# A change to a kernel

A Trainium2 kernel in Tile for eight cores. Each change is traced through the code before it is run; then its result is given, and at the end why.

## The inputs

From the reference program:

~~~python
kernel_name = 'mk_adj_resnorm_d4_adj_128_a78b43'
~~~

The reference program's inputs, by name, type and shape, before any split over the cores:

~~~text
x: bfloat16 [32, 512, 128]
adj: bfloat16 [512, 512]
L0_gnn_q: bfloat16 [128, 128]
L0_gnn_k: bfloat16 [128, 128]
L0_gnn_v: bfloat16 [128, 128]
L1_gnn_Wi: bfloat16 [128, 128]
L1_gnn_bi: bfloat16 [128]
L1_gnn_We: bfloat16 [256, 1]
L1_gnn_be: bfloat16 [1]
L1_gnn_Wn: bfloat16 [256, 128]
L1_gnn_bn: bfloat16 [128]
L1_gnn_Wm: bfloat16 [256, 128]
L1_gnn_bm: bfloat16 [128]
L2_gnn_weight: bfloat16 [3, 1, 128, 128]
L2_gnn_bias: bfloat16 [1, 1, 128]
L3_gnn_w3_w: bfloat16 [128, 256]
L3_gnn_w3_b: bfloat16 [128]
L3_gnn_u3_w: bfloat16 [128, 128]
L3_gnn_u3_b: bfloat16 [128]
L3_gnn_w4_w: bfloat16 [128, 256]
L3_gnn_w4_b: bfloat16 [128]
L3_gnn_w5_w: bfloat16 [128, 256]
L3_gnn_w5_b: bfloat16 [128]
L3_gnn_u5_w: bfloat16 [128, 128]
L3_gnn_u5_b: bfloat16 [128]
~~~

## The kernel

This version passes the check below.

~~~python
import math
from concourse import mybir
from concourse.libnrt import PhysicalAddress, get_dma_mask_from_physical, logical_to_physical_core_id
from concourse.masks import make_identity
ALU = mybir.AluOpType
ACT = mybir.ActivationFunctionType
F32 = mybir.dt.float32
F16 = mybir.dt.float16
BF16 = mybir.dt.bfloat16
NB = 4
P = 128
C = 4
N = 512
EPS = 1e-5
SKEW = 3
def input_shard_spec():
    return {"x": (("core_a", "core_b", "hbm"), None, None)}
def kernel(tc, ins, outs):
    nc = tc.nc
    out = outs[0]
    import contextlib
    with contextlib.ExitStack() as ctx:
        const = ctx.enter_context(tc.sbuf_pool(name="const", bufs=1))
        keep = ctx.enter_context(tc.sbuf_pool(name="keep", bufs=1))
        work = ctx.enter_context(tc.sbuf_pool(name="work", bufs=1))
        psum = ctx.enter_context(tc.psum_pool(name="psum", bufs=1))
        def psB(dtype=F32, b=3):
            return psum.tile([P, 512], dtype, name=f"psB{b}", tag=f"B{b}", bufs=2)
        idb = const.tile([P, P], BF16, name="idb")
        make_identity(nc, idb[:])
        idh = const.tile([P, P], F16, name="idh")
        nc.vector.tensor_copy(idh[:], idb[:])
        ones = const.tile([P, P], F16, name="ones")
        nc.vector.memset(ones[:], 1.0)
        neghalf = const.tile([P, 4], F32, name="neghalf")
        nc.vector.memset(neghalf[:], -0.5)
        sel = const.tile([P, P], BF16, name="sel")
        nc.gpsimd.memset(sel[:], 0.0)
        nc.gpsimd.memset(sel[0:1], 1.0)
        def load(name, src, shape, eng):
            t = const.tile(shape, BF16, name=name)
            eng.dma_start(out=t[:], in_=src)
            return t
        def load_x(b, eng):
            t = keep.tile([P, C, P], BF16, name=f"xb{b}")
            eng.dma_start(out=t[:], in_=ins["x"][b].rearrange("(p c) d -> p c d", c=C))
            return t
        xb = [None] * NB
        q_s = load("q_s", ins["L0_gnn_q"][:, :], [P, P], nc.sync)
        k_s = load("k_s", ins["L0_gnn_k"][:, :], [P, P], nc.scalar)
        xb[0] = load_x(0, nc.sync)
        xb[1] = load_x(1, nc.scalar)
        v_s = load("v_s", ins["L0_gnn_v"][:, :], [P, P], nc.scalar)
        adjb = load("adjb", ins["adj"][:, :].rearrange("(p c) m -> p c m", c=C), [P, C, N], nc.sync)
        xb[2] = load_x(2, nc.sync)
        xb[3] = load_x(3, nc.sync)
        bias_b = const.tile([P, 8], BF16, name="bias_b")
        cols = ["L1_gnn_bi", "L1_gnn_bn", "L3_gnn_w3_b", "L3_gnn_u3_b", "L3_gnn_w4_b", "L3_gnn_w5_b", "L3_gnn_u5_b"]
        def load_col(i):
            nc.sync.dma_start(out=bias_b[:, i : i + 1], in_=ins[cols[i]][:].unsqueeze(1))
        Wi = load("Wi", ins["L1_gnn_Wi"][:, :], [P, P], nc.sync)
        load_col(0)
        nc.sync.dma_start(out=bias_b[:, 7:8], in_=ins["L1_gnn_be"][:].partition_broadcast(P))
        We = load("We", ins["L1_gnn_We"][:, :].rearrange("(t p) o -> p (t o)", p=P), [P, 2], nc.sync)
        Wn = load("Wn", ins["L1_gnn_Wn"][:, :].rearrange("(t p) o -> p t o", p=P), [P, 2, P], nc.sync)
        load_col(1)
        Wm = load("Wm", ins["L1_gnn_Wm"][:, :].rearrange("(t p) o -> p t o", p=P), [P, 2, P], nc.sync)
        bm = const.tile([P, P], BF16, name="bm")
        nc.sync.dma_start(out=bm[:], in_=ins["L1_gnn_bm"][:].partition_broadcast(P))
        W2 = load("W2", ins["L2_gnn_weight"][:, :, :, :].rearrange("k a c d -> c (k a) d"), [P, 3, P], nc.sync)
        b2 = const.tile([P, P], BF16, name="b2")
        nc.sync.dma_start(
            out=b2[:], in_=ins["L2_gnn_bias"][:, :, :].rearrange("a b d -> (a b d)").partition_broadcast(P)
        )
        w3 = load("w3", ins["L3_gnn_w3_w"][:, :], [P, 256], nc.sync)
        w4 = load("w4", ins["L3_gnn_w4_w"][:, :], [P, 256], nc.sync)
        w5 = load("w5", ins["L3_gnn_w5_w"][:, :], [P, 256], nc.sync)
        u3 = load("u3", ins["L3_gnn_u3_w"][:, :], [P, P], nc.sync)
        u5 = load("u5", ins["L3_gnn_u5_w"][:, :], [P, P], nc.sync)
        for i in range(2, 7):
            load_col(i)
        def transpose_to(dst, src, ident, dt):
            ps = psB(dt)
            nc.tensor.transpose(ps[:, 0:P], src, ident)
            nc.vector.tensor_copy(dst, ps[:, 0:P])
        qT = const.tile([P, P], BF16, name="qT")
        kT = const.tile([P, P], BF16, name="kT")
        M = const.tile([P, P], F16, name="M")
        adjT = const.tile([P, C, N], BF16, name="adjT")
        hm = const.tile([P, C, N], F16, name="hm")
        We_rep = const.tile([P, P], BF16, name="We_rep")
        bf = const.tile([P, 8], F32, name="bf")
        bi, bn, be = bf[:, 0:1], bf[:, 1:2], bf[:, 7:8]
        b1 = const.tile([P, 2], F32, name="b1")
        bm1 = const.tile([P, P], F32, name="bm1")
        deg = const.tile([P, C], F32, name="deg")
        dv = const.tile([P, C], F32, name="dv")
        dg = const.tile([P, C, P], F16, name="dg")
        AhT = const.tile([P, C, N], F16, name="AhT")
        WA = const.tile([P, P], F16, name="WA")
        WB = const.tile([P, P], F16, name="WB")
        WC = const.tile([P, P], F16, name="WC")
        tw = const.tile([P, P], F32, name="tw")
        tw2 = const.tile([P, P], F32, name="tw2")
        G3 = const.tile([P, 3, P], F16, name="G3")
        u3T = const.tile([P, P], BF16, name="u3T")
        u5T = const.tile([P, P], BF16, name="u5T")
        b_zr = const.tile([P, 4], F32, name="b_zr")
        def prep_qk():
            transpose_to(qT[:], q_s[:], idb[:], BF16)
            transpose_to(kT[:], k_s[:], idb[:], BF16)
            ps = psB()
            nc.tensor.matmul(ps[:, 0:P], lhsT=qT[:], rhs=kT[:], start=True, stop=True)
            nc.vector.tensor_scalar(M[:], ps[:, 0:P], 1.0 / (8.0 * math.sqrt(128.0)), None, ALU.mult)
        def prep_adj():
            for m in range(C):
                ps = psB(BF16)
                for c in range(C):
                    nc.tensor.transpose(ps[:, c * P : (c + 1) * P], adjb[:, c, m::4], idb[:])
                nc.vector.tensor_copy(adjT[:, m, :], ps[:])
        def prep_rest():
            nc.vector.tensor_copy(bf[:, 0:1], bias_b[:, 0:1])
            nc.vector.tensor_copy(bf[:, 7:8], bias_b[:, 7:8])
            nc.vector.tensor_copy(bf[:, 1:2], bias_b[:, 1:2])
            nc.vector.tensor_scalar(b1[:], bf[:, 0:2], 1.0, None, ALU.add)
            nc.vector.tensor_copy(We_rep[:], We[:, 1:2].to_broadcast([P, P]))
            yield
            nc.gpsimd.tensor_scalar(hm[:], adjT[:], 0.0, 0.005, ALU.is_equal, ALU.mult)
            nc.gpsimd.tensor_tensor(hm[:], hm[:], adjT[:], ALU.add)
            nc.vector.tensor_scalar(hm[:], hm[:], 0.5, None, ALU.mult)
            ps = psB()
            nc.tensor.matmul(ps[:, 0:P], lhsT=ones[:], rhs=Wm[:, 0], start=True, stop=True)
            nc.vector.tensor_sub(bm1[:], bm[:], ps[:, 0:P])
            yield
            ps = psB()
            for c in range(C):
                for m in range(C):
                    nc.tensor.matmul(
                        ps[:, c : c + 1], lhsT=adjT[:, m, c * P : (c + 1) * P], rhs=ones[:, 0:1],
                        start=m == 0, stop=m == C - 1,
                    )
            nc.vector.tensor_copy(deg[:], ps[:, 0:C])
            nc.gpsimd.tensor_tensor(dv[:], deg[:], neghalf[:], ALU.pow)
            yield
            for c in range(C):
                nc.vector.tensor_scalar(dg[:, c], idh[:], dv[:, c : c + 1], None, ALU.mult)
            ps = psB()
            nc.tensor.matmul(ps[:], lhsT=ones[:], rhs=dg[:].rearrange("p c d -> p (c d)"), start=True, stop=True)
            for m in range(C):
                nc.vector.scalar_tensor_tensor(AhT[:, m], adjT[:, m], dv[:, m : m + 1], ps[:], ALU.mult, ALU.mult)
                yield
            nc.gpsimd.tensor_tensor(tw[:], W2[:, 0], W2[:, 1], ALU.add)
            nc.gpsimd.tensor_tensor(WA[:], tw[:], W2[:, 2], ALU.add)
            nc.gpsimd.tensor_scalar(tw2[:], W2[:, 2], -4.0, None, ALU.mult)
            nc.gpsimd.tensor_tensor(WB[:], tw2[:], W2[:, 1], ALU.subtract)
            nc.gpsimd.tensor_scalar(WC[:], W2[:, 2], 2.0, None, ALU.mult)
            yield
            for i, w in enumerate((w3, w4, w5)):
                ps = psB()
                nc.tensor.matmul(ps[:, 0:P], lhsT=w[:, 0:P], rhs=idb[:], start=True, stop=False)
                nc.tensor.matmul(ps[:, 0:P], lhsT=w[:, P : 2 * P], rhs=idb[:], start=False, stop=True)
                nc.vector.tensor_copy(G3[:, i], ps[:, 0:P])
                yield
            transpose_to(u3T[:], u3[:], idb[:], BF16)
            transpose_to(u5T[:], u5[:], idb[:], BF16)
            nc.vector.tensor_copy(bf[:, 2:7], bias_b[:, 2:7])
            nc.vector.tensor_add(b_zr[:, 0:1], bf[:, 2:3], bf[:, 3:4])
            nc.vector.tensor_add(b_zr[:, 1:2], bf[:, 4:5], bf[:, 3:4])
            nc.vector.tensor_add(b_zr[:, 2:3], bf[:, 5:6], bf[:, 6:7])
            yield
        def ck(t, c):
            return t[:, c * P : (c + 1) * P]
        def copy_a(dst, src):
            nc.scalar.activation(dst, src, ACT.Copy)
        def layer_norm(b, s, dst):
            st = work.tile([P, C, 6], F32, name=f"st{b}")
            mv = work.tile([P, C, 2], F32, name=f"mv{b}")
            for c in range(C):
                nc.vector.bn_stats(st[:, c], s[:, c])
            for c in range(C):
                nc.vector.bn_aggr(mv[:, c], st[:, c])
            yield
            ve = work.tile([P, C], F32, name=f"ve{b}")
            rs = work.tile([P, C], F32, name=f"rs{b}")
            nc.gpsimd.tensor_scalar(ve[:], mv[:, :, 1], EPS, None, ALU.add)
            nc.gpsimd.tensor_tensor(rs[:], ve[:], neghalf[:], ALU.pow)
            yield
            for c in range(C):
                nc.vector.tensor_scalar(dst[:, c], s[:, c], mv[:, c, 0:1], rs[:, c : c + 1], ALU.subtract, ALU.mult)
            yield
        def to_feature(b, dst, src, ident=None, dt=F16):
            ps = psB(dt, b)
            for c in range(C):
                nc.tensor.transpose(ck(ps, c), src[:, c], (ident or idh)[:])
            nc.vector.tensor_copy(dst[:], ps[:])
        def elu_plus_1(b, dst, ps, bias, bias_plus_1):
            u = work.tile([P, N], F16, name=f"elu_u{b}", tag=f"d{b}")
            nc.vector.tensor_scalar(u[:], ps[:], bias, 0.0, ALU.add, ALU.min)
            e = work.tile([P, N], F16, name=f"elu_e{b}", tag=f"b{b}")
            nc.scalar.activation(e[:], u[:], ACT.Exp)
            nc.vector.scalar_tensor_tensor(dst[:], ps[:], bias_plus_1, e[:], ALU.add, ALU.max)
        def weighted(b, pairs, src):
            halves = []
            for h in range(2):
                ps = psB(F32, b).rearrange("p (c f) -> p c f", c=2)
                for j in range(2):
                    for m in range(C):
                        nc.tensor.matmul(
                            ps[:, j, 0:129], lhsT=ck(pairs[:, m], 2 * h + j), rhs=src[:, m], start=m == 0, stop=m == C - 1
                        )
                halves.append(ps)
            return halves
        fin = keep.tile([P, NB, C, P], BF16, name="fin")
        def batch(b):
            xT = work.tile([P, N], BF16, name=f"xT{b}", tag=f"a{b}")
            to_feature(b, xT, xb[b], idb, BF16)
            if b == 0:
                prep_qk()
            yield
            YT = work.tile([P, N], F16, name=f"YT{b}", tag=f"b{b}")
            ps = psB(F32, b)
            nc.tensor.matmul(ps[:], lhsT=M[:], rhs=xT[:], start=True, stop=True)
            copy_a(YT[:], ps[:])
            yield
            th = work.tile([P, C, N], F16, name=f"th{b}", tag=f"T{b}")
            if b == 0:
                prep_adj()
            for m in range(C):
                ps = psB(F32, b)
                nc.tensor.matmul(ps[:], lhsT=ck(xT, m), rhs=YT[:], start=True, stop=True)
                nc.scalar.activation(th[:, m], ps[:], ACT.Tanh)
            yield
            xv = work.tile([P, C, 129], F16, name=f"xv{b}", tag=f"p{b}")
            nc.gpsimd.memset(xv[:, :, 128:129], 1.0)
            ps = psB(F32, b)
            for c in range(C):
                nc.tensor.matmul(ck(ps, c), lhsT=ck(xT, c), rhs=v_s[:], start=True, stop=True)
            copy_a(xv[:, :, 0:P], ps[:].rearrange("p (c d) -> p c d", c=C))
            yield
            E = work.tile([P, C, N], F16, name=f"E{b}")
            nc.scalar.activation(E[:], th[:], ACT.Exp, scale=8.0)
            nc.vector.tensor_mul(E[:], E[:], adjT[:])
            yield
            halves = weighted(b, E, xv)
            rec = work.tile([P, C], F32, name=f"rec{b}")
            s = work.tile([P, C, P], F32, name=f"s{b}")
            for h, ps in enumerate(halves):
                nc.vector.reciprocal(rec[:, 2 * h : 2 * h + 2], ps[:, :, 128])
                for j in range(2):
                    c = 2 * h + j
                    nc.vector.scalar_tensor_tensor(
                        s[:, c], ps[:, j, 0:P], rec[:, c : c + 1], xb[b][:, c], ALU.mult, ALU.add
                    )
            yield
            x1 = work.tile([P, C, P], F16, name=f"x1_{b}")
            yield from layer_norm(b, s, x1)
            x1T = work.tile([P, N], F16, name=f"x1T{b}", tag=f"a{b}")
            to_feature(b, x1T, x1)
            x1b = work.tile([P, C, P], F32, name=f"x1b{b}")
            nc.gpsimd.tensor_tensor(x1b[:], x1[:], bm1[:].unsqueeze(1).to_broadcast([P, C, P]), ALU.add)
            yield
            xhT = work.tile([P, N], F16, name=f"xhT{b}", tag=f"c{b}")
            ps = psB(F32, b)
            nc.tensor.matmul(ps[:], lhsT=Wi[:], rhs=x1T[:], start=True, stop=True)
            elu_plus_1(b, xhT, ps, bi, b1[:, 0:1])
            nc.vector.tensor_scalar(xhT[:], xhT[:], -1.0, None, ALU.add)
            yield
            ps = psB(F32, b)
            for c in range(C):
                nc.tensor.matmul(ps[:, c : c + 1], lhsT=ck(xhT, c), rhs=We[:, 0:1], start=True, stop=True)
            asb = work.tile([P, C], F32, name=f"asb{b}")
            nc.vector.tensor_scalar(asb[:], ps[:, 0:C], be, 0.5, ALU.add, ALU.mult)
            pt = psB(F32, b)
            nc.tensor.matmul(pt[:], lhsT=We_rep[:], rhs=xhT[:], start=True, stop=True)
            e = work.tile([P, C, N], F16, name=f"e{b}", tag=f"T{b}")
            for c in range(C):
                nc.scalar.activation(e[:, c], pt[:], ACT.Tanh, bias=asb[:, c : c + 1], scale=0.5)
            yield
            P1 = work.tile([P, C, 129], F16, name=f"P1{b}", tag=f"p{b}")
            nc.gpsimd.memset(P1[:, :, 128:129], 1.0)
            Q = work.tile([P, C, P], F16, name=f"Q{b}")
            for t, dst in ((0, P1[:, :, 0:P]), (1, Q[:])):
                ps = psB(F32, b)
                for c in range(C):
                    nc.tensor.matmul(ck(ps, c), lhsT=ck(xhT, c), rhs=Wn[:, t], start=True, stop=True)
                copy_a(dst, ps[:].rearrange("p (c d) -> p c d", c=C))
            yield
            for c in range(C):
                nc.vector.scalar_tensor_tensor(e[:, c], e[:, c], 1.0, hm[:, c], ALU.add, ALU.mult)
            yield
            halves = weighted(b, e, P1)
            rsum = work.tile([P, C], F32, name=f"rsum{b}")
            rp = work.tile([P, C, P], F16, name=f"rp{b}")
            for h, ps in enumerate(halves):
                nc.vector.tensor_copy(rsum[:, 2 * h : 2 * h + 2], ps[:, :, 128])
                for j in range(2):
                    c = 2 * h + j
                    nc.vector.scalar_tensor_tensor(
                        rp[:, c], Q[:, c], rsum[:, c : c + 1], ps[:, j, 0:P], ALU.mult, ALU.add
                    )
            yield
            ps = psB(F16, b)
            for c in range(C):
                nc.tensor.transpose(ck(ps, c), rp[:, c], idh[:])
            rT = work.tile([P, N], F16, name=f"rT{b}", tag=f"a{b}")
            elu_plus_1(b, rT, ps, bn, b1[:, 1:2])
            yield
            ps = psB(F32, b)
            for c in range(C):
                nc.tensor.matmul(ck(ps, c), lhsT=ck(rT, c), rhs=Wm[:, 0], start=True, stop=False)
                nc.tensor.matmul(ck(ps, c), lhsT=ck(xhT, c), rhs=Wm[:, 1], start=False, stop=True)
            s = work.tile([P, C, P], F32, name=f"s{b}")
            nc.vector.tensor_add(s[:], ps[:].rearrange("p (c d) -> p c d", c=C), x1b[:])
            yield
            x2 = work.tile([P, C, P], F16, name=f"x2_{b}")
            yield from layer_norm(b, s, x2)
            x2T = work.tile([P, N], F16, name=f"x2T{b}", tag=f"c{b}")
            to_feature(b, x2T, x2)
            yield
            U = work.tile([P, C, P], F16, name=f"U{b}", tag=f"b{b}")
            ps = psB(F32, b)
            for c in range(C):
                nc.tensor.matmul(ck(ps, c), lhsT=ck(x2T, c), rhs=WC[:], start=True, stop=True)
            copy_a(U[:], ps[:].rearrange("p (c d) -> p c d", c=C))
            yield
            def propagate(src, W, biased):
                ps = psB(F32, b)
                for c in range(C):
                    if biased:
                        nc.tensor.matmul(ck(ps, c), lhsT=sel[:], rhs=b2[:], start=True, stop=False)
                    nc.tensor.matmul(
                        ck(ps, c), lhsT=ck(x2T, c), rhs=W[:], start=not biased, stop=False
                    )
                    for m in range(C):
                        nc.tensor.matmul(
                            ck(ps, c), lhsT=ck(AhT[:, m], c), rhs=src[:, m], start=False, stop=m == C - 1,
                        )
                return ps[:].rearrange("p (c d) -> p c d", c=C)
            V = work.tile([P, C, P], F16, name=f"V{b}", tag=f"d{b}")
            copy_a(V[:], propagate(U, WB, False))
            yield
            s = work.tile([P, C, P], F32, name=f"s{b}")
            nc.vector.scalar_tensor_tensor(s[:], propagate(V, WA, True), 0.0, x2[:], ALU.max, ALU.add)
            yield
            x3 = work.tile([P, C, P], F16, name=f"x3_{b}")
            yield from layer_norm(b, s, x3)
            hT = work.tile([P, N], F16, name=f"hT{b}")
            to_feature(b, hT, x3)
            yield
            htok = x3
            for step in range(5):
                ps = psB(F32, b)
                for m in range(C):
                    nc.tensor.matmul(ps[:], lhsT=htok[:, m], rhs=adjT[:, m], start=m == 0, stop=m == C - 1)
                mT = work.tile([P, N], F16, name=f"mT{b}", tag=f"a{b}")
                copy_a(mT[:], ps[:])
                yield
                g = []
                for i in (1, 0):
                    ps = psB(F32, b)
                    nc.tensor.matmul(ps[:], lhsT=u3T[:], rhs=hT[:], start=True, stop=False)
                    nc.tensor.matmul(ps[:], lhsT=G3[:, i], rhs=mT[:], start=False, stop=True)
                    t = work.tile([P, N], F16, name=f"g{i}{b}", tag=f"{'cb'[i]}{b}")
                    nc.scalar.activation(t[:], ps[:], ACT.Sigmoid, bias=b_zr[:, i : i + 1])
                    g.append(t)
                r, z = g
                yield
                rh = work.tile([P, N], F16, name=f"rh{b}", tag=f"d{b}")
                nc.vector.tensor_mul(rh[:], r[:], hT[:])
                ps = psB(F32, b)
                nc.tensor.matmul(ps[:], lhsT=G3[:, 2], rhs=mT[:], start=True, stop=False)
                nc.tensor.matmul(ps[:], lhsT=u5T[:], rhs=rh[:], start=False, stop=True)
                yield
                hv = work.tile([P, N], F16, name=f"hv{b}")
                nc.scalar.activation(hv[:], ps[:], ACT.Tanh, bias=b_zr[:, 2:3])
                nc.vector.tensor_sub(hv[:], hv[:], hT[:])
                nc.vector.tensor_mul(hv[:], hv[:], z[:])
                nc.vector.tensor_add(hT[:], hT[:], hv[:])
                yield
                ps = psB(F16, b)
                for c in range(C):
                    nc.tensor.transpose(ck(ps, c), ck(hT, c), idh[:])
                p3 = ps[:].rearrange("p (c d) -> p c d", c=C)
                if step < 4:
                    htok = work.tile([P, C, P], F16, name=f"htok{b}")
                    nc.vector.tensor_copy(htok[:], p3)
                    yield
            s = work.tile([P, C, P], F32, name=f"s{b}")
            nc.vector.tensor_add(s[:], p3, x3[:])
            yield from layer_norm(b, s, fin[:, b])
        every = keep.tile([P, 8, NB, C * P], BF16, name="every")
        with tc.collective(replica_groups=[list(range(8))], shared_outs=[every[:]], sems=NB) as cc:
            def gather(b):
                outv = out[:, :, :].rearrange("(r b) (p c) d -> b p r (c d)", b=NB, c=C)[b]
                finv = fin[:, b].rearrange("p c d -> p (c d)")
                for arm in tc.SwitchCoreId([mybir.EngineType.Pool, mybir.EngineType.SP], n=256):
                    rank = arm.logical % 8
                    chip = arm.logical - rank
                    dst = logical_to_physical_core_id(chip, arm.node_id_4)
                    if rank:
                        pa = PhysicalAddress.from_phys(dst, node_id=arm.node_id_4)
                        cc.remote_dma(
                            every[:, rank, b], finv, remote_sem=cc.sems[b], pid=pa.pnc, routing_id=pa.rid,
                            dma_engine_mask=get_dma_mask_from_physical(int(arm) % 128, dst),
                        )
                    else:
                        nc.sync.dma_start(out=outv[:, 0], in_=finv)
                        if b == first_gather:
                            cc.wait_entry_barrier(synchronizes=[every[:]])
                        total = 0
                        for r in range(1, 8):
                            src = logical_to_physical_core_id(chip + r, arm.node_id_4)
                            total += get_dma_mask_from_physical(src, dst).bit_count()
                        cc.wait_inc(cc.sems[b], total, acquire=[every[:, 1:8, b]])
                        nc.sync.dma_start(out=outv[:, 1:8], in_=every[:, 1:8, b])
            first_gather = 0
            live = [batch(b) for b in range(NB)]
            prep = prep_rest()
            age = [0] * NB
            rnd = 0
            while any(live):
                for b in range(NB):
                    if live[b] is None or (SKEW > 99 and any(live[:b])) or rnd < b * (SKEW % 100):
                        continue
                    try:
                        next(live[b])
                    except StopIteration:
                        live[b] = None
                        gather(b)
                if rnd >= 4:
                    next(prep, None)
                rnd += 1
~~~

## The check

Each version is built for the chip and then run in the instruction-level simulator with its race detector on. The run must end, and the outputs must be finite and agree with the reference within bounds. A version can fail by a data race, a semaphore race, a deadlock, NaN or inf, wrong values, a read of memory that it has not written, or a refusal by the build. The simulator fills memory that was never written with NaN and refuses most reads of bytes that still belong to an earlier tile. Tile gives a tile its slot at its first write; tiles of one tag take their slots in the order in which the code first writes them, while other ready work may be reordered; a deadlock over slots is found when the kernel is built.

## Change 1, to the kernel above

~~~diff
--- before.py
+++ after.py
@@ -57,13 +57,13 @@
         bias_b = const.tile([P, 8], BF16, name="bias_b")
         cols = ["L1_gnn_bi", "L1_gnn_bn", "L3_gnn_w3_b", "L3_gnn_u3_b", "L3_gnn_w4_b", "L3_gnn_w5_b", "L3_gnn_u5_b"]
         def load_col(i):
-            nc.sync.dma_start(out=bias_b[:, i : i + 1], in_=ins[cols[i]][:].unsqueeze(1))
+            nc.gpsimd.dma_start(out=bias_b[:, i : i + 1], in_=ins[cols[i]][:].unsqueeze(1))
         Wi = load("Wi", ins["L1_gnn_Wi"][:, :], [P, P], nc.sync)
-        load_col(0)
-        nc.sync.dma_start(out=bias_b[:, 7:8], in_=ins["L1_gnn_be"][:].partition_broadcast(P))
+        for i in range(7):
+            load_col(i)
+        nc.gpsimd.dma_start(out=bias_b[:, 7:8], in_=ins["L1_gnn_be"][:].partition_broadcast(P))
         We = load("We", ins["L1_gnn_We"][:, :].rearrange("(t p) o -> p (t o)", p=P), [P, 2], nc.sync)
         Wn = load("Wn", ins["L1_gnn_Wn"][:, :].rearrange("(t p) o -> p t o", p=P), [P, 2, P], nc.sync)
-        load_col(1)
         Wm = load("Wm", ins["L1_gnn_Wm"][:, :].rearrange("(t p) o -> p t o", p=P), [P, 2, P], nc.sync)
         bm = const.tile([P, P], BF16, name="bm")
         nc.sync.dma_start(out=bm[:], in_=ins["L1_gnn_bm"][:].partition_broadcast(P))
@@ -77,8 +77,6 @@
         w5 = load("w5", ins["L3_gnn_w5_w"][:, :], [P, 256], nc.sync)
         u3 = load("u3", ins["L3_gnn_u3_w"][:, :], [P, P], nc.sync)
         u5 = load("u5", ins["L3_gnn_u5_w"][:, :], [P, P], nc.sync)
-        for i in range(2, 7):
-            load_col(i)
         def transpose_to(dst, src, ident, dt):
             ps = psB(dt)
             nc.tensor.transpose(ps[:, 0:P], src, ident)
@@ -90,8 +88,9 @@
         hm = const.tile([P, C, N], F16, name="hm")
         We_rep = const.tile([P, P], BF16, name="We_rep")
         bf = const.tile([P, 8], F32, name="bf")
-        bi, bn, be = bf[:, 0:1], bf[:, 1:2], bf[:, 7:8]
+        be = bf[:, 7:8]
         b1 = const.tile([P, 2], F32, name="b1")
+        nb = const.tile([P, 2], F32, name="nb")
         bm1 = const.tile([P, P], F32, name="bm1")
         deg = const.tile([P, C], F32, name="deg")
         dv = const.tile([P, C], F32, name="dv")
@@ -119,15 +118,15 @@
                     nc.tensor.transpose(ps[:, c * P : (c + 1) * P], adjb[:, c, m::4], idb[:])
                 nc.vector.tensor_copy(adjT[:, m, :], ps[:])
         def prep_rest():
-            nc.vector.tensor_copy(bf[:, 0:1], bias_b[:, 0:1])
-            nc.vector.tensor_copy(bf[:, 7:8], bias_b[:, 7:8])
-            nc.vector.tensor_copy(bf[:, 1:2], bias_b[:, 1:2])
+            nc.vector.tensor_copy(bf[:], bias_b[:])
             nc.vector.tensor_scalar(b1[:], bf[:, 0:2], 1.0, None, ALU.add)
+            nc.vector.tensor_scalar(nb[:], bf[:, 0:2], -1.0, None, ALU.mult)
             nc.vector.tensor_copy(We_rep[:], We[:, 1:2].to_broadcast([P, P]))
             yield
-            nc.gpsimd.tensor_scalar(hm[:], adjT[:], 0.0, 0.005, ALU.is_equal, ALU.mult)
-            nc.gpsimd.tensor_tensor(hm[:], hm[:], adjT[:], ALU.add)
+            nc.vector.tensor_scalar(hm[:], adjT[:], 0.0, 0.005, ALU.is_equal, ALU.mult)
+            nc.vector.tensor_add(hm[:], hm[:], adjT[:])
             nc.vector.tensor_scalar(hm[:], hm[:], 0.5, None, ALU.mult)
+            yield
             ps = psB()
             nc.tensor.matmul(ps[:, 0:P], lhsT=ones[:], rhs=Wm[:, 0], start=True, stop=True)
             nc.vector.tensor_sub(bm1[:], bm[:], ps[:, 0:P])
@@ -163,7 +162,6 @@
                 yield
             transpose_to(u3T[:], u3[:], idb[:], BF16)
             transpose_to(u5T[:], u5[:], idb[:], BF16)
-            nc.vector.tensor_copy(bf[:, 2:7], bias_b[:, 2:7])
             nc.vector.tensor_add(b_zr[:, 0:1], bf[:, 2:3], bf[:, 3:4])
             nc.vector.tensor_add(b_zr[:, 1:2], bf[:, 4:5], bf[:, 3:4])
             nc.vector.tensor_add(b_zr[:, 2:3], bf[:, 5:6], bf[:, 6:7])
@@ -184,20 +182,24 @@
             rs = work.tile([P, C], F32, name=f"rs{b}")
             nc.gpsimd.tensor_scalar(ve[:], mv[:, :, 1], EPS, None, ALU.add)
             nc.gpsimd.tensor_tensor(rs[:], ve[:], neghalf[:], ALU.pow)
-            yield
-            for c in range(C):
-                nc.vector.tensor_scalar(dst[:, c], s[:, c], mv[:, c, 0:1], rs[:, c : c + 1], ALU.subtract, ALU.mult)
+            nm = work.tile([P, 1], F32, name=f"nm{b}")
+            nc.gpsimd.scalar_tensor_tensor(nm[:], mv[:, 3, 0:1], -1.0, rs[:, 3:4], ALU.mult, ALU.mult)
+            yield
+            nc.scalar.activation(dst[:, 3], s[:, 3], ACT.Identity, bias=nm[:], scale=rs[:, 3:4])
+            for c in range(3):
+                eng = nc.gpsimd if c == 2 else nc.vector
+                eng.tensor_scalar(dst[:, c], s[:, c], mv[:, c, 0:1], rs[:, c : c + 1], ALU.subtract, ALU.mult)
             yield
         def to_feature(b, dst, src, ident=None, dt=F16):
             ps = psB(dt, b)
             for c in range(C):
                 nc.tensor.transpose(ck(ps, c), src[:, c], (ident or idh)[:])
             nc.vector.tensor_copy(dst[:], ps[:])
-        def elu_plus_1(b, dst, ps, bias, bias_plus_1):
+        def elu_plus_1(b, dst, ps, neg_bias, bias_plus_1):
             u = work.tile([P, N], F16, name=f"elu_u{b}", tag=f"d{b}")
-            nc.vector.tensor_scalar(u[:], ps[:], bias, 0.0, ALU.add, ALU.min)
+            nc.scalar.activation(u[:], ps[:], ACT.Relu, bias=neg_bias, scale=-1.0)
             e = work.tile([P, N], F16, name=f"elu_e{b}", tag=f"b{b}")
-            nc.scalar.activation(e[:], u[:], ACT.Exp)
+            nc.scalar.activation(e[:], u[:], ACT.Exp, scale=-1.0)
             nc.vector.scalar_tensor_tensor(dst[:], ps[:], bias_plus_1, e[:], ALU.add, ALU.max)
         def weighted(b, pairs, src):
             halves = []
@@ -262,7 +264,7 @@
             xhT = work.tile([P, N], F16, name=f"xhT{b}", tag=f"c{b}")
             ps = psB(F32, b)
             nc.tensor.matmul(ps[:], lhsT=Wi[:], rhs=x1T[:], start=True, stop=True)
-            elu_plus_1(b, xhT, ps, bi, b1[:, 0:1])
+            elu_plus_1(b, xhT, ps, nb[:, 0:1], b1[:, 0:1])
             nc.vector.tensor_scalar(xhT[:], xhT[:], -1.0, None, ALU.add)
             yield
             ps = psB(F32, b)
@@ -285,8 +287,8 @@
                     nc.tensor.matmul(ck(ps, c), lhsT=ck(xhT, c), rhs=Wn[:, t], start=True, stop=True)
                 copy_a(dst, ps[:].rearrange("p (c d) -> p c d", c=C))
             yield
-            for c in range(C):
-                nc.vector.scalar_tensor_tensor(e[:, c], e[:, c], 1.0, hm[:, c], ALU.add, ALU.mult)
+            nc.vector.tensor_scalar(e[:], e[:], 1.0, None, ALU.add)
+            nc.vector.tensor_mul(e[:], e[:], hm[:])
             yield
             halves = weighted(b, e, P1)
             rsum = work.tile([P, C], F32, name=f"rsum{b}")
@@ -303,7 +305,7 @@
             for c in range(C):
                 nc.tensor.transpose(ck(ps, c), rp[:, c], idh[:])
             rT = work.tile([P, N], F16, name=f"rT{b}", tag=f"a{b}")
-            elu_plus_1(b, rT, ps, bn, b1[:, 1:2])
+            elu_plus_1(b, rT, ps, nb[:, 1:2], b1[:, 1:2])
             yield
             ps = psB(F32, b)
             for c in range(C):
@@ -420,7 +422,7 @@
             rnd = 0
             while any(live):
                 for b in range(NB):
-                    if live[b] is None or (SKEW > 99 and any(live[:b])) or rnd < b * (SKEW % 100):
+                    if live[b] is None or rnd < b * SKEW:
                         continue
                     try:
                         next(live[b])
~~~

### Trace

1. The hunks in order.
- `load_col` issues on `nc.gpsimd`; all seven columns and the `be` broadcast are loaded right after `Wi`. Touches `bias_b` columns 0 to 7.
- The later `load_col(1)` and `range(2, 7)` calls go.
- Names `bi`, `bn` go; new const tile `nb` [P, 2] F32.
- `prep_rest`: one `bf` copy of all eight columns, `nb` written, `hm` built on VectorE, one extra `yield` before `bm1`; the late `bf[:, 2:7]` copy goes.
- `layer_norm`: new work tile `nm{b}` [P, 1]; chunk 3 on ScalarE, chunk 2 on GpSimd, chunks 0 and 1 on VectorE.
- `elu_plus_1`: Relu on ScalarE with negated bias, then Exp with scale -1. Tags `d{b}`, `b{b}` are kept.
- Both callers pass `nb`.
- The `e` times `hm` step becomes two whole-tile VectorE instructions.
- The SKEW test is shortened.

2. Does every `bias_b` column have a writer before `nc.vector.tensor_copy(bf[:], bias_b[:])`? `for i in range(7): load_col(i)` writes columns 0 to 6; `out=bias_b[:, 7:8]` writes column 7. All eight are issued in code before `prep_rest` is advanced, and Tile makes the copy wait for each. The DMAs are BF16 to BF16, with no transpose; the Trainium skill's DMA page restricts only the transpose away from GpSimd, and gives plain copies to either kind of queue. Each is 128 runs of 2 bytes, far from a descriptor limit. The destinations are disjoint. The loads close.

3. `bf` readers: `b1` and `nb` read columns 0:2, `be` is column 7, `b_zr` reads 2 to 6. The single copy covers all of them, in the generator's first segment. The removed late copy leaves no reader without a writer. Remaining uses of `bi` and `bn`: the two `elu_plus_1` calls, both changed. No name is left undefined.

4. Does the extra `yield` delay a writer past its first reader in code order? `next(prep, None)` first runs at `rnd` 4, after the batches of that round. Batch 0 runs its segment r in round r. Prep is now:
- rnd 4: `bf`, `b1`, `nb`, `We_rep`.
- rnd 5: `hm`. rnd 6: `bm1`. rnd 7: `deg`, `dv`.
- rnd 8 to 11: `dg`, then `AhT` m = 0, 1, 2, 3.
- rnd 12: `WA`, `WB`, `WC`. rnd 13, 14, 15: `G3` 0, 1, 2. rnd 16: `u3T`, `u5T`, `b_zr`.

Batch 0: segment 4 `E`, 5 `s`, 6 to 8 `layer_norm`, 9 `x1b` (reads `bm1`), 10 first ELU (reads `nb`, `b1`), 11 tanh (`be`, `We_rep`), 12 `P1`, 13 `hm` read, 14 `weighted`, 15 second ELU, 16 `s`, 17 to 19 `layer_norm`, 20 `x2T`, 21 `U` (reads `WC`), 22 `V` (`AhT`, `WB`). `bm1` is written in round 6 and read in 9; `hm` 5 against 13; `WC` 12 against 21; `G3` 13 to 15 and `b_zr` 16 against the GRU, past 23. Every writer precedes its reader. Batches 1 to 3 start at rounds 3, 6 and 9, so they read later still.

5. Does the longer-lived prep PSUM tile block tag `B3`, with `bufs=2`? `ps` of the `dg` matmul is written in round 8 and last read in round 11. Batch 3 takes its first `B3` tile in round 9 (`xT`), the second in round 10 (`YT`), and four in round 11 (`th`), before prep's m = 3 read in the code. The held tile needs only `AhT` m = 1, 2 and 3, which read `adjT`, `dv` and `ps` and write a const tile with its own space; none depends on a batch 3 tile. So even if a batch 3 tile must wait for that slot, the `AhT` instructions are ready and may go ahead. With one slot held, batch 3's tiles in rounds 9 to 11 are used one at a time, so the other slot also suffices. Batch 3's two-tile `weighted` falls in round 14, when prep holds nothing across a yield. No cycle forms.

6. `elu_plus_1`. With x = ps + bias: `ACT.Relu, bias=neg_bias, scale=-1.0` gives max(-ps - bias, 0) = -min(x, 0). The Exp with `scale=-1.0` gives exp(min(x, 0)). `max(ps + bias + 1, e)` is ELU + 1, as before. Sample: x = -2 gives u = 2, e = 0.135, x + 1 = -1, result 0.135. x = 3 gives u = 0, e = 1, result 4. The argument to Exp is never positive, so it cannot overflow. `nb` is -bias through `ALU.mult` by -1.

7. Bank access: ScalarE reads `ps`, and VectorE reads the same bank afterwards. The VectorE instruction needs `e`, which needs `u`, so the two reads are ordered by data. The second caller's `ps` is an F16 PSUM tile; the Trainium skill's PSUM page lets ScalarE read any dtype there. `u` sits on tag `d{b}` and `e` on `b{b}`: earlier holders (`YT`) are read out by round 2 of that batch, and `U`, `V` come later. No conflict here.

8. `layer_norm`. `nm` = (mean × -1) × rstd for chunk 3. ScalarE's func(scale × in + bias) then gives rstd·s - mean·rstd, equal to the subtract and multiply of the other chunks. `nm` and `rs` are per-partition F32 pointers in SBUF, legal as bias and scale. The single-slot `nm{b}` is rewritten in the next norm only after the ScalarE read, which Tile tracks. Chunks: ScalarE 3, VectorE 0 and 1, GpSimd 2; c = 0 to 3 all written once.

9. GpSimd legality: operands `mv`, `rs`, `ve`, `s`, `dst` are all SBUF, so the ban on PSUM is not met. Its `scalar_tensor_tensor` is new in this kernel; the Trainium skill does not say whether GpSimd takes that form. That leaves a small build risk. `nm` reads `rs` that the preceding Pool instruction wrote, but on the same partitions, hence the same Q7 core, and Tile adds any needed wait.

10. Final norm: `fin[:, b]` is BF16 and now has three writers. `gather(b)` is called after `StopIteration`, so all three writes precede `finv`'s DMA in code and are dependencies of it. The collective's waits and counts are untouched. Pool already carried `ve` and `rs` for later batches beside the gathers, and the added Pool work waits only on its own core's data, so no cross-core cycle appears.

11. `hm` on VectorE: (adj == 0)·0.005, plus adj, times 0.5; same order and dtypes. The in-place operands coincide exactly rather than shifting. `e` + 1 is rounded to F16 before the multiply: for tanh in [-1, -0.5] the sum is exact, elsewhere the relative error is about 2^-11. That is the same size as the F16 result's own rounding.

12. `rnd < b * SKEW`: with SKEW = 3 the old `SKEW % 100` is 3 and the `> 99` term is false. Same schedule. Space grows by `nb` and four `nm` tiles, small.

13. No definite fault stands. The riskiest new access is the later-held `B3` tile, closed by `AhT`'s independence from batch 3. The next is `bm1` shifted one round, closed by round 6 against round 9. The residual doubt is the GpSimd `scalar_tensor_tensor` form. The forecast is a pass.

Verdict before the run: it passes the check (chance of passing: 83 in 100).

### Result

The version was refused by the build.

~~~text
ValueError: I-356: Engine Pool is invalid for TensorScalarPtr instruction. Must be DVE. A scalar_tensor_tensor runs only on the Vector engine (DVE), and the compiler refuses the program. Use nc.vector.scalar_tensor_tensor
~~~

## Trying a fix

Steps 9 and 13 left this open as a residual doubt about whether GpSimd takes the form. The message settles it: Engine Pool is invalid for TensorScalarPtr and must be DVE, which hits `nc.gpsimd.scalar_tensor_tensor(nm[:], ...)`, the only such call on `nc.gpsimd`. A repair can put the same product on `nc.vector`.

~~~diff
--- before.py
+++ after.py
@@ -184,5 +184,5 @@
             nc.gpsimd.tensor_tensor(rs[:], ve[:], neghalf[:], ALU.pow)
             nm = work.tile([P, 1], F32, name=f"nm{b}")
-            nc.gpsimd.scalar_tensor_tensor(nm[:], mv[:, 3, 0:1], -1.0, rs[:, 3:4], ALU.mult, ALU.mult)
+            nc.vector.scalar_tensor_tensor(nm[:], mv[:, 3, 0:1], -1.0, rs[:, 3:4], ALU.mult, ALU.mult)
             yield
             nc.scalar.activation(dst[:, 3], s[:, 3], ACT.Identity, bias=nm[:], scale=rs[:, 3:4])
~~~

VectorE takes `scalar_tensor_tensor`, as many printed lines show, and `mv` and `rs` are full-partition SBUF operands. The new Pool-to-VectorE wait on `rs` is one that the normalising chunks already need, and it closes no cycle. The remaining risk is a fault that the refusal hid: the GpSimd `tensor_scalar` with two pointer scalars for chunk 2, the column loads on the Pool queue, or the tolerance after the extra F16 rounding of `e`. Chance of passing: 82 in 100.

The patched version passed the check.

The run confirms that the build accepts the `nm` line on `nc.vector` and that nothing behind the refusal fails the check; the patched version was not run on a chip. The patch cures the fault for the check with the same product. It gives up only the placement of `nm` on Pool. A Pool `tensor_tensor` product followed by a `tensor_scalar` with -1.0 might keep that placement, but no run tested it.

## Why change 1 failed

The rule that decides the case is about the pairing of engine and instruction form: a `scalar_tensor_tensor` is for the Vector engine alone. It comes from the build's message. Shapes, dtypes and operand memory play no part in it. Before the change every `scalar_tensor_tensor` in the kernel was issued on `nc.vector`, and `layer_norm` gave Pool only a `tensor_scalar` and a `tensor_tensor`.

On a chip. The build refuses this version, so no program exists and nothing reaches a chip.

The trace in hindsight. Step 9 went wrong. It reached the line and checked the memory of the operands, but it left the engine's support for the form open and called it "a small build risk"; step 13 then forecast a pass, which the verdict put at 83 in 100. The printed code gave a cue: all the passing kernel's `scalar_tensor_tensor` calls are on `nc.vector`, while its compute calls on `nc.gpsimd` are `tensor_scalar`, `tensor_tensor` and `memset`. That does not prove the rule, but it made the new pairing one to doubt more.

Step 4's table holds on a recount: with a yield after each m, `AhT` m = 0 to 3 is issued in rounds 8 to 11, `WA` to `WC` in round 12, the three `G3` products in rounds 13 to 15, and the `u3T` and `u5T` transposes in round 16. Step 5's claim that batch 3's tiles in rounds 9 to 11 are used one at a time holds for the printed segments. The patched version leaves both as they were.

Step 10 miscounts the writes of `fin[:, b]`: three engines write it, but in four instructions, one per chunk. All four precede `gather(b)` in the code, so its conclusion stands.

To carry over. When a change moves or adds an instruction on GpSimd, check that this engine takes that instruction form as well as its operands' memory; `scalar_tensor_tensor` is accepted on VectorE only.
